# A change to a kernel

A Trainium2 kernel in raw Bass. Each change is traced through the code before it is run; then its result is given, and at the end why.

## The inputs

From the reference program:

~~~python
kernel_name = 'mk_lm_tower_d1_tok_ids1024_r4_9ceb83'
~~~

The reference program's inputs, by name, type and shape:

~~~text
x: int32 [8, 512]
L0_tok_W: float32 [50257, 256]
L0_tok_lora_A: float32 [8, 50257]
L0_tok_lora_B: float32 [256, 8]
L0_attn_W_Q: float32 [16, 256, 1]
L0_attn_W_K: float32 [16, 256, 1]
L0_attn_W_V: float32 [16, 256, 64]
L0_attn_W_O: float32 [256, 64, 16]
L0_ffn_W: float32 [256, 256]
L0_ffn_b: float32 [256]
L0_ffn_lora_down: float32 [4, 100]
L0_ffn_lora_up: float32 [50, 4]
L0_ffn_down_aux: float32 [100, 256]
L0_ffn_up_aux: float32 [256, 50]
~~~

## The kernel

This version passes the check below. Parts that the changes do not touch are left out, as marked.

~~~python
from contextlib import ExitStack
import concourse.bass as bass
from concourse import mybir
F32 = mybir.dt.float32
F32R = mybir.dt.float32r
I32 = mybir.dt.int32
ALU = mybir.AluOpType
ACT = mybir.ActivationFunctionType
P = 128
BATCHES = 8
C = 4
T = C * P
D = 256
KD = D // P
H = 16
E = 64
HE = H * E
PAIRS = HE // P
G = 4
HG = H // G
FEAT = 2
R = 8
COPIES = 4
QKV = HE + 2 * H
THIRD = QKV // 3
VLAST = HE - 2 * THIRD
ROW = D + R
LN_EPS = 1e-5
DEN_EPS = 1e-6
LORA_SCALE = 16.0 / 8.0
QUARTER_PI = 3.141592653589793 / 4
FACTORS = 4
N_THIRDS = 3 * C
C_CAUSAL, C_ONES, C_IDENT = 0, P, 2 * P
C_LO_K, C_LO_Q, C_HEAD, C_HALFPI = 3 * P, 3 * P + 1, 3 * P + 2, 3 * P + 2 + HG
C_EPS, C_POWER = C_HALFPI + 1, C_HALFPI + 2
N_CONST = C_POWER + 1
AHEAD = [(0, 3), (1, 1), (1, 2), (1, 3), (2, 1), (2, 2), (2, 3), (3, 1), (3, 3)]
class Batch:
    def __init__(self, fixed, reg=None):
        self.fixed, self.reg = fixed, reg
        self.parity = fixed % 2
    def __add__(self, n):
        return Batch(self.fixed + n, self.reg)
    def times(self, n, k=0):
        v = self.fixed * n + k
        return v if self.reg is None else self.reg * (2 * n) + v
def third(b, n):
    if b.reg is None and b.fixed == 0:
        return (n, 2) if n < C else ((n - C) // 2, (n - C) % 2)
    return n // 3, n % 3
def done(b, per, k):
    return b.times(per, k)
def done_parity(b, per, k):
    v = (b.fixed // 2) * per + k
    return v if b.reg is None else b.reg * per + v
def tower(nc, idx, table, wqkv, wo, wff, ld_t, lu_t, da, ua_t, lb_t, bias, consts, out):
    with ExitStack() as ctx:
        def sb(name, shape, dt=F32):
            return ctx.enter_context(nc.sbuf_tensor(name, shape, dt))
        def sem(name):
            return ctx.enter_context(nc.semaphore(name))
# ... lines 63 to 68 left out
        wqkv_hi, wqkv_lo = (sb(f"wqkv_{n}", [P, KD, QKV], F32R) for n in ("hi", "lo"))
        wo_hi, wo_lo = (sb(f"wo_{n}", [P, PAIRS, D], F32R) for n in ("hi", "lo"))
        wff_hi, wff_lo = (sb(f"wff_{n}", [P, KD, D], F32R) for n in ("hi", "lo"))
        lb_stack = sb("lb_stack", [P, D], F32R)
        bias_sb = sb("bias_sb", [P, D])
# ... lines 74 to 76 left out
        h1 = sb("h1", [P, 2, C, D])
        h2 = sb("h2", [P, C, D])
        y1, y2 = sb("y1", [P, C, D]), sb("y2", [P, C, D])
        y1_hi, y1_lo = (sb(f"y1_{n}", [P, KD, T], F32R) for n in ("hi", "lo"))
        y2_hi, y2_lo = (sb(f"y2_{n}", [P, KD, T], F32R) for n in ("hi", "lo"))
# ... lines 82 to 85 left out
        V = sb("V", [P, C, HE])
# ... lines 87 to 101 left out
        at_hi, at_lo = (sb(f"at_{n}", [P, PAIRS, C, P], F32R) for n in ("hi", "lo"))
        outb = sb("outb", [P, 2, C, D])
        raw_qkv = V[:, :, :].rearrange("p c n -> p (c n)")[:, 0:KD * QKV].rearrange("p (k n) -> p k n", k=KD)
        raw_wo = outb[:, :, :, :].rearrange("p a c n -> p (a c) n")
        raw_ff = sb("raw_ff", [P, KD, D])[:, :, :]
        raw_da, raw_ua, raw_ld, raw_lu = (h2[:, i, :] for i in range(4))
        raw_lb, low1, low2, lb2 = (y2[:, i, :] for i in range(4))
        ps = ctx.enter_context(nc.psum_tensor("ps", [P, 8, 512], F32))
        heads_ps = ps[:, 0:2, :].rearrange("p a (b t) -> p (a b) t", t=P)
        proj_ps = [ps[:, 4 - i, :].rearrange("p (c n) -> p c n", n=D) for i in range(2)]
        def third_ps(n):
            return ps[:, 3 + (1 + n) % 2, 0:THIRD]
# ... lines 114 to 116 left out
        s_cst, s_idx, s_wqkv, s_wo, s_lb, s_factors, s_ff, s_bias = (
            sem(n) for n in ("cst_loaded", "idx_loaded", "wqkv_loaded", "wo_loaded", "lora_b_loaded",
                             "low_rank_loaded", "wff_loaded", "bias_loaded"))
        s_zero, s_gzero, s_low, s_whi, s_wdone, s_lb2, s_lbhi = (
            sem(n) for n in ("zeros_ready", "group_zeros_ready", "low_rank_mm", "w_hi_ready", "w_ready", "lb2_ready", "lb_hi_ready"))
        s_lowc, s_wff, s_lbs = sem("low_rank_copied"), sem("wff_whole"), sem("lb_stack_ready")
        s_idxc = sem("idx_copied")
        s_gather = [sem(f"gathered{i}") for i in range(2)]
        s_arep, s_atp, s_ahi, s_ast, s_lora, s_h1 = (
            sem(n) for n in ("a_rep_ready", "a_turned", "a_hi_ready", "a_stack_ready", "lora_mm", "h1_ready"))
# ... lines 127 to 129 left out
        s_rstd = [sem(f"ln{i}_rstd") for i in (1, 2)]
        s_y = [sem(f"y{i}_ready") for i in (1, 2)]
        s_ytp = [sem(f"y{i}_turned") for i in (1, 2)]
        s_yhi = [sem(f"y{i}_hi_ready") for i in (1, 2)]
# ... lines 134 to 145 left out
        s_keep = sem("h1_kept")
        s_omm, s_h2, s_h2b, s_ffmm, s_out = (
            sem(n) for n in ("proj_mm", "h2_ready", "h2_bias_added", "ffn_mm", "out_ready"))
        s_stored = [sem(f"stored{i}") for i in range(2)]
        def iterations(eng, run):
            run(Batch(0), True, False)
            with eng.Fori(0, (BATCHES - 2) // 2) as i:
                run(Batch(1, i), False, False)
                run(Batch(2, i), False, False)
            run(Batch(BATCHES - 1), False, True)
        def added(b, pairs):
            return done(b, 2, pairs + 2)
        block = ctx.enter_context(nc.Block())
        @block.sync
        def _(sp):
            for i in range(2):
                sp.sem_inc(s_stored[i], 16)
            sp.dma_start(idx_sb[:, :], idx).then_inc(s_idx, 16)
            for dst, src in ((raw_ld, ld_t), (raw_da, da), (raw_lu, lu_t), (raw_ua, ua_t)):
                sp.dma_start(dst[0:src.shape[0], 0:src.shape[1]], src).then_inc(s_factors, 16)
            sp.wait_ge(s_zero, 1)
            for c in range(COPIES):
                sp.dma_start(raw_lb[R * c:R * (c + 1), :], lb_t).then_inc(s_lb, 16)
            sp.dma_start(raw_ff, wff.rearrange("(k p) n -> p k n", p=P)).then_inc(s_ff, 16)
            sp.dma_start(bias_sb[:, :], bias.partition_broadcast(P)).then_inc(s_bias, 16)
            def store(b):
                sp.wait_ge(s_out, added(b, 2))
                rows = out[bass.ds(b.times(T), T), :].rearrange("(c p) n -> p c n", p=P)
                sp.dma_start(rows, outb[:, b.parity, :, :]).then_inc(s_stored[b.parity], 16)
            def run(b, first, last):
                if not first:
                    store(b + -1)
            iterations(sp, run)
            e = Batch(BATCHES - 1)
            for pair in range(2):
                sp.wait_ge(s_out, added(e, pair + 1))
                first_row = e.fixed * T + 2 * pair * P
                rows = out[first_row:first_row + 2 * P, :].rearrange("(c p) n -> p c n", p=P)
                sp.dma_start(rows, outb[:, e.parity, 2 * pair:2 * pair + 2, :]).then_inc(s_stored[e.parity], 16)
            for i in range(2):
                sp.wait_ge(s_stored[i], 16 * (BATCHES // 2 + 1 + i))
        @block.gpsimd
        def _(pool):
            def gather(b, fresh=False):
                if not fresh:
                    pool.wait_ge(s_h1, done(b + -2, 2, 2))
                nc.gpsimd.tensor_copy(idx_cur[:, b.parity, :], idx_sb[:, bass.ds(b.times(C), C)]).then_inc(s_idxc, 1)
                pool.wait_ge(s_idxc, done(b, 1, 1))
                nc.gpsimd.tensor_tensor(idx_seen[:, :], idx_cur[:, b.parity, :], idx_cur[:, b.parity, :], ALU.add)
                for c in range(C):
                    pool.indirect_dma_start(
                        out=emb[:, b.parity, c, :], out_offset=None, in_=table,
                        in_offset=bass.IndirectOffsetOnAxis(ap=idx_cur[:, b.parity, c:c + 1], axis=0),
                    ).then_inc(s_gather[b.parity], 16)
            def add_bias(b):
                pool.wait_ge(s_h2, done(b, 2, 2))
                pool.wait_ge(s_stored[b.parity], done_parity(b, 16, 16))
                nc.gpsimd.tensor_tensor(outb[:, b.parity, :, :], h2[:, :, :],
                                        bias_sb[:, :].unsqueeze(1).to_broadcast([P, C, D]),
                                        ALU.add).then_inc(s_h2b, 1)
            def norm_rstd(which, b, pair):
                pool.wait_ge(s_mv[which], done(b, 2, pair + 1))
                c = slice(2 * pair, 2 * pair + 2)
                cols = [cst[:, i:i + 1].to_broadcast([P, 2]) for i in (C_EPS, C_POWER)]
                nc.gpsimd.tensor_tensor(ln_ve[which][:, c], ln_mv[which][:, c, 1], cols[0],
                                        ALU.add).then_inc(s_ve[which], 1)
                pool.wait_ge(s_ve[which], done(b, 2, pair + 1))
                nc.gpsimd.tensor_tensor(ln_rstd[which][:, c], ln_ve[which][:, c], cols[1],
                                        ALU.pow).then_inc(s_rstd[which], 1)
            pool.wait_ge(s_idx, 16)
            b0 = Batch(0)
            gather(b0, fresh=True)
            for x in (k_group, q_group):
                last = nc.gpsimd.memset(x[:, :, :].bitcast(F32), 0.0)
            last.then_inc(s_gzero, 1)
            pool.wait_ge(s_bias, 16)
            pool.wait_ge(s_cst, 16)
            norm_rstd(0, b0, 0)
            norm_rstd(0, b0, 1)
            def run(b, first, last):
                prev, nxt = b + -1, b + 1
                if not last:
                    gather(nxt, fresh=first)
                if not last:
                    norm_rstd(0, nxt, 0)
                    norm_rstd(0, nxt, 1)
                if not first:
                    norm_rstd(1, prev, 0)
                    norm_rstd(1, prev, 1)
                    add_bias(prev)
            iterations(pool, run)
            e = Batch(BATCHES - 1)
            norm_rstd(1, e, 0)
            norm_rstd(1, e, 1)
            add_bias(e)
        @block.tensor
        def _(pe):
            def mm(*args, **kw):
                return nc.tensor.matmul(*args, skip_group_check=True, **kw)
            def split_mm(dst, lhs, rhs, slabs):
                n = 0
                for k in range(slabs):
                    for x, w in ((0, 0), (1, 0), (0, 1)):
                        last = mm(dst, lhs(x, k), rhs(w, k), start=(n == 0), stop=(n == 3 * slabs - 1))
                        n += 1
                return last
            def low_rank():
                pe.wait_ge(s_factors, 16 * FACTORS)
                mm(misc[0:4, 0:D], raw_ld[0:100, 0:4], raw_da[0:100, :], start=True, stop=True).then_inc(s_low, 1)
                pe.wait_ge(s_lowc, 1)
                mm(misc[0:50, 0:D], raw_lu[0:4, 0:50], low1[0:4, :], start=True, stop=True).then_inc(s_low, 1)
                pe.wait_ge(s_lowc, 2)
                for k in range(KD):
                    last = mm(misc_pair[:, k, :], low2[0:50, k * P:(k + 1) * P], raw_ua[0:50, :],
                              start=(k == 0), stop=True)
                last.then_inc(s_low, 1)
            def turn(src):
                for c in range(C):
                    last = nc.tensor.transpose(misc[:, c * P:(c + 1) * P], src(c), ident)
                return last
            def turn_a(b):
                pe.wait_ge(s_arep, done(b, 1, 1))
                turn(lambda c: a_rep[:, c, :]).then_inc(s_atp, 1)
            def lora(b, pair):
                pe.wait_ge(s_ast, done(b, 1, 1))
                for i in range(2):
                    t = (2 * pair + i) * P
                    last = mm(misc_pair[:, i, :], a_stack[:, t:t + P], lb_stack[:, :], start=(i == 0), stop=True)
                last.then_inc(s_lora, 1)
            def turn_y(which, y, b, pair):
                pe.wait_ge(s_y[which], done(b, 2, pair + 1))
                for i in range(2):
                    for k in range(KD):
                        j = k * 2 + i
                        last = nc.tensor.transpose(misc[:, j * P:(j + 1) * P], y[:, 2 * pair + i, k * P:(k + 1) * P],
                                                   ident)
                last.then_inc(s_ytp[which], 1)
            def qkv(b, n):
# ... lines 284 to 291 left out
                elif b.reg is not None or b.fixed > 0:
                    pe.wait_ge(s_h2, done(b + -2, 2, n + 1))
                split_mm(third_ps(n), lambda x, k: parts[x][:, k, c * P:(c + 1) * P],
                         lambda x, k: w[x][:, k, j * THIRD:(j + 1) * THIRD], KD).then_inc(s_vmm, 1)
            def out_proj(b, c, halves=(0, 1)):
                if b.reg is None and b.fixed == 0 and c == 0:
                    pe.wait_ge(s_wdone, 3)
                parts, w = (at_hi, at_lo), (wo_hi, wo_lo)
                dst = proj_ps[c // 2][:, c % 2, :]
                for half in halves:
                    pe.wait_ge(s_atlo, done(b, 2 * C, 2 * c + half + 1))
                    if c % 2 == 0 and half == 0:
                        if b.reg is not None or b.fixed < BATCHES - 1:
                            pe.wait_ge(s_vev, done(b + 1, N_THIRDS, N_THIRDS - 1 + c // 2))
                        else:
                            pe.wait_ge(s_h2, done(b + -1, 2, c // 2 + 1))
                    slabs = PAIRS // 2
                    for k in range(half * slabs, (half + 1) * slabs):
                        for x, v in ((0, 0), (1, 0), (0, 1)):
                            last = mm(dst, parts[x][:, k, c, :], w[v][:, k, :], start=(k == 0 and x + v == 0),
                                      stop=(k == PAIRS - 1 and v == 1))
                    if c % 2 == 1 and half == 1:
                        last.then_inc(s_omm, 1)
            def k_sums(b):
                pe.wait_ge(s_fk, done(b, 1, 1))
                mm(misc[:, 0:C * H * FEAT], causal, fk[:, :, :].rearrange("p c n -> p (c n)"), start=True, stop=False)
                n = H * FEAT
                for c in range(C - 1):
                    later = C - 1 - c
                    last = mm(misc[:, (c + 1) * n:C * n].rearrange("p (c n) -> p c n", n=n), ones,
                              fk[:, c, :].unsqueeze(1).to_broadcast([P, later, n]), start=False, stop=(c == C - 2))
                last.then_inc(s_cumk, 1)
            def turn_k(b):
                pe.wait_ge(s_krep, done(b, 1, 1))
                turn(lambda c: k_rep[:, c, :]).then_inc(s_ktp, 1)
            def turn_q(b):
                pe.wait_ge(s_qrep, done(b, 1, 1))
                turn(lambda c: q_rep[:, c, :]).then_inc(s_qtp, 1)
            def weights(b, c, g):
                n = c * G + g
                if n == 0:
                    pe.wait_ge(s_kgrp, done(b, 1, 1))
                    pe.wait_ge(s_qhead, done(b, 1, 1))
                if n >= 2:
                    pe.wait_ge(s_wts, done(b, C * G, n - 1))
                mm(ps[:, 5 + n % 2, :].rearrange("p (h t) -> p h t", t=P), k_group[:, g, c * P:(c + 1) * P],
                   q_head[:, :, c * P:(c + 1) * P], start=True, stop=True).then_inc(s_wmm, 1)
            def cross(b, c, half):
                if c > 0:
                    pe.wait_ge(s_atlo, done(b, 2 * C, 2 * c - 1 + half))
                    if half == 0:
                        pe.wait_ge(s_st, done(b, C - 1, c))
                    if (c, half) == (1, 0):
                        pe.wait_ge(s_qgrp, done(b, 1, 1))
                    for i in range(4 * half, 4 * half + 4):
                        mm(heads_ps[:, i, :], st[:, (i % 2) * P:(i % 2 + 1) * P],
                           q_group[:, i // 2, c * P:(c + 1) * P], start=(i % 4 == 0), stop=False)
                elif b.reg is not None or b.fixed > 0:
                    pe.wait_ge(s_atlo, done(b + -1, 2 * C, 2 * C - 1 + half))
            def state(b, c):
                if c > 0:
                    pe.wait_ge(s_stm, done(b, C - 1, c))
                for g in range(G):
                    last = mm(state_ps[32 * g:32 * (g + 1), :], k_rep[:, c, 32 * g:32 * (g + 1)],
                              V[:, c, g * HG * E:(g + 1) * HG * E], start=(c == 0), stop=True,
                              tile_position=(0, 32 * g))
                last.then_inc(s_stmm, 1)
            def attend(b, c, g):
                pe.wait_ge(s_wts, done(b, C * G, c * G + g + 1))
                for h in range(g * HG, (g + 1) * HG):
                    half = slice(64 * (h % 2), 64 * (h % 2) + 64)
                    opens = c == 0 and h % 8 < 2
                    last = mm(heads_ps[half, h // 2, :], V[:, c, h * E:(h + 1) * E], wts[:, c % 2, h, :],
                              start=opens, stop=(h % 8 >= 6))
                last.then_inc(s_at, 1)
            def ffn(b, pair):
                parts, w = (y2_hi, y2_lo), (wff_hi, wff_lo)
                pe.wait_ge(s_ylo[1], done(b, 2, pair + 1))
                for i in range(2):
                    t = (2 * pair + i) * P
                    last = split_mm(misc_pair[:, i, :], lambda x, k: parts[x][:, k, t:t + P],
                                    lambda x, k: w[x][:, k, :], KD)
                last.then_inc(s_ffmm, 1)
            misc_read = []
            def with_misc(step, *args, until):
                if misc_read:
                    pe.wait_ge(*misc_read.pop())
                step(*args)
                misc_read.append(until)
            def do_turn_a(b):
                with_misc(turn_a, b, until=(s_ast, done(b, 1, 1)))
            def do_lora(b, pair):
                with_misc(lora, b, pair, until=(s_h1, done(b, 2, pair + 1)))
            def do_turn_y(which, y, b, pair):
                with_misc(turn_y, which, y, b, pair, until=(s_ylo[which], done(b, 2, pair + 1)))
            def do_ffn(b, pair):
                with_misc(ffn, b, pair, until=(s_out, added(b, pair + 1)))
            with_misc(low_rank, until=(s_wff, 1))
            pe.wait_ge(s_cst, 16)
            b0 = Batch(0)
            do_turn_a(b0)
            pe.wait_ge(s_lbs, 1)
            for pair in range(2):
                do_lora(b0, pair)
            for pair in range(2):
                do_turn_y(0, y1, b0, pair)
            pe.wait_ge(s_wdone, 1)
            for n in range(C):
                qkv(b0, n)
            def between(b, c, g, first, last):
                prev, nxt = b + -1, b + 1
                if not last:
                    if (c, g) == (1, 0):
                        do_turn_y(0, y1, nxt, 1)
                    if (c, g) in AHEAD:
                        qkv(nxt, AHEAD.index((c, g)))
                if not first:
                    if (c, g) == (2, 0):
                        do_turn_y(1, y2, prev, 0)
                    if (c, g) == (2, 2):
                        do_turn_y(1, y2, prev, 1)
                    if (c, g) == (3, 0):
                        do_ffn(prev, 0)
                    if (c, g) == (3, 2):
                        do_ffn(prev, 1)
                if last:
                    if c > 0 and g == 3:
                        out_proj(b, c - 1)
                    if (c, g) == (3, 3):
                        do_turn_y(1, y2, b, 0)
            def run(b, first, last):
                prev, nxt = b + -1, b + 1
                def step(i):
                    if first:
                        qkv(b, C + i)
                    else:
                        out_proj(prev, i // 2, (i % 2,))
                if not first:
                    qkv(b, N_THIRDS - 3)
                    misc_read.append((s_out, added(b + -2, 2)))
                if not last:
                    do_turn_a(nxt)
                if not first:
                    qkv(b, N_THIRDS - 2)
                    qkv(b, N_THIRDS - 1)
                step(0)
                if not last:
                    do_lora(nxt, 0)
                step(1)
                with_misc(k_sums, b, until=(s_prod, done(b, 1, 1)))
                step(2)
                with_misc(turn_k, b, until=(s_kmix, done(b, 1, 1)))
                step(3)
                with_misc(turn_q, b, until=(s_qmix, done(b, 1, 1)))
                step(4)
                step(5)
                if not last:
                    do_turn_y(0, y1, nxt, 0)
                step(6)
                if not last:
                    do_lora(nxt, 1)
                weights(b, 0, 0)
                weights(b, 0, 1)
                step(7)
                if first:
                    pe.wait_ge(s_vev, N_THIRDS)
                for c in range(C):
                    cross(b, c, 0)
                    for g in range(G):
                        if g < 2:
                            weights(b, c, g + 2)
                        elif c < C - 1:
                            weights(b, c + 1, g - 2)
                        attend(b, c, g)
                        if g == 1:
                            cross(b, c, 1)
                            if c < C - 1:
                                state(b, c)
                        between(b, c, g, first, last)
                if not last:
                    misc_read.clear()
            iterations(pe, run)
            e = Batch(BATCHES - 1)
            out_proj(e, C - 1)
            do_ffn(e, 0)
            do_turn_y(1, y2, e, 1)
            do_ffn(e, 1)
        @block.scalar
        def _(act):
            def copy(dst, src):
                return nc.scalar.activation(dst, src, ACT.Copy)
            def v_copy(b, n):
                act.wait_ge(s_vmm, done(b, N_THIRDS, n + 1))
                c, j = third(b, n)
                src = third_ps(n)
                if j < 2:
                    copy(V[:, c, j * THIRD:(j + 1) * THIRD], src).then_inc(s_vev, 1)
                else:
                    copy(V[:, c, 2 * THIRD:HE], src[:, 0:VLAST])
                    nc.scalar.activation(th[:, c, :], src[:, VLAST:THIRD], ACT.Tanh).then_inc(s_vev, 1)
            def features(b):
                th_whole = C if b.reg is None and b.fixed == 0 else N_THIRDS
                act.wait_ge(s_vev, done(b, N_THIRDS, th_whole))
                for f, ready, o in ((fk, s_fk, H), (fq, s_fq, 0)):
                    pairs = f[:, :, :].rearrange("p c (h f) -> p c h f", f=FEAT)
                    nc.scalar.activation(pairs[:, :, :, 0], th[:, :, o:o + H], ACT.Sin, scale=QUARTER_PI,
                                         bias=cst[:, C_HALFPI:C_HALFPI + 1])
                    nc.scalar.activation(pairs[:, :, :, 1], th[:, :, o:o + H], ACT.Sin,
                                         scale=QUARTER_PI).then_inc(ready, 1)
            def hi_of_misc(turned, ready, mixed_before):
                act.wait_ge(*turned)
                if mixed_before is not None:
                    act.wait_ge(*mixed_before)
                copy(round_hi[:, :], misc).then_inc(ready, 1)
            def k_groups(b):
                act.wait_ge(s_kmix, done(b, 1, 1))
                act.wait_ge(s_gzero, 1)
                for g in range(G):
                    rows = slice(32 * g, 32 * (g + 1))
                    last = copy(k_group[rows, g, :], k_mix[rows, :])
                last.then_inc(s_kgrp, 1)
            def q_groups(b):
                act.wait_ge(s_qmix, done(b, 1, 1))
                for g in range(G):
                    rows = slice(32 * g, 32 * (g + 1))
                    last = copy(q_group[rows, g, :], q_mix[rows, :])
                last.then_inc(s_qgrp, 1)
            def keep(b, first):
                if not first:
                    act.wait_ge(s_h2b, done(b + -1, 1, 1))
                copy(h2[:, :, :], h1[:, b.parity, :, :]).then_inc(s_keep, 1)
            def y_hi(which, hi, b, pair):
                act.wait_ge(s_ytp[which], done(b, 2, pair + 1))
                copy(hi[:, :, 2 * pair * P:2 * (pair + 1) * P], misc.rearrange("p (k t) -> p k t", k=KD))\
                    .then_inc(s_yhi[which], 1)
            def state_hi(b, c):
                act.wait_ge(s_stm, done(b, C - 1, c + 1))
                copy(st_hi[:, :], st_mask[:, :, :].rearrange("p h e -> p (h e)")).then_inc(s_sthi, 1)
            def heads_hi(b, c, half):
                act.wait_ge(s_at, done(b, C * G, c * G + 2 * half + 2))
                i = slice(4 * half, 4 * half + 4)
                copy(at_hi[:, i, c, :], heads_ps[:, i, :]).then_inc(s_athi, 1)
            act.dma_start(cst[:, :], consts).then_inc(s_cst, 16)
            act.wait_ge(s_factors, 16 * FACTORS)
            act.dma_start(raw_qkv, wqkv.rearrange("(k p) n -> p k n", p=P)).then_inc(s_wqkv, 16)
            act.dma_start(raw_wo, wo.rearrange("(k p) n -> p k n", p=P)).then_inc(s_wo, 16)
            act.wait_ge(s_cst, 16)
            nc.scalar.activation(rden[:, 0:1], cst[:, 0:1], ACT.Silu)
            act.wait_ge(s_low, 1)
            copy(low1[0:4, :], misc[0:4, 0:D]).then_inc(s_lowc, 1)
            act.wait_ge(s_low, 2)
            copy(low2[0:50, :], misc[0:50, 0:D]).then_inc(s_lowc, 1)
            act.wait_ge(s_lb2, 1)
            copy(round_hi[:, 0:D], lb2).then_inc(s_lbhi, 1)
            act.wait_ge(s_wqkv, 16)
            copy(wqkv_hi[:, :, :], raw_qkv).then_inc(s_whi, 1)
            b0 = Batch(0)
            hi_of_misc((s_atp, 1), s_ahi, (s_lbs, 1))
            act.wait_ge(s_wo, 16)
            copy(wo_hi[:, :, :], raw_wo).then_inc(s_whi, 1)
            y_hi(0, y1_hi, b0, 0)
            y_hi(0, y1_hi, b0, 1)
            act.wait_ge(s_wdone, 1)
            for n in range(C):
                v_copy(b0, n)
            act.wait_ge(s_wff, 1)
            copy(wff_hi[:, :, :], raw_ff).then_inc(s_whi, 1)
            def run(b, first, last):
                prev, nxt = b + -1, b + 1
                def left(*steps):
                    if first:
                        for i in steps:
                            v_copy(b, C + i)
                if not first:
                    v_copy(b, N_THIRDS - 3)
                if not last:
                    hi_of_misc((s_atp, done(nxt, 1, 1)), s_ahi, None)
                if not first:
                    v_copy(b, N_THIRDS - 2)
                    v_copy(b, N_THIRDS - 1)
                features(b)
                left(0, 1, 2)
                hi_of_misc((s_ktp, done(b, 1, 1)), s_khi, (s_ast, done(nxt if not last else b, 1, 1)))
                left(3)
                hi_of_misc((s_qtp, done(b, 1, 1)), s_qhi, (s_kmix, done(b, 1, 1)))
                left(4)
                k_groups(b)
                left(5)
                if not last:
                    y_hi(0, y1_hi, nxt, 0)
                left(6)
                q_groups(b)
                left(7)
                for c in range(C):
                    def ahead(*groups):
                        if not last:
                            for n, place in enumerate(AHEAD):
                                if place[0] == c and place[1] in groups:
                                    v_copy(nxt, n)
                    if c == 1 and not last:
                        y_hi(0, y1_hi, nxt, 1)
                    if c == 2 and not first:
                        y_hi(1, y2_hi, prev, 0)
                    heads_hi(b, c, 0)
                    if c < C - 1:
                        state_hi(b, c)
                    ahead(1, 2)
                    if c == 2 and not first:
                        y_hi(1, y2_hi, prev, 1)
                    if c == 2 and last:
                        keep(b, first)
                    heads_hi(b, c, 1)
                    ahead(3)
                    if c == 2 and not last:
                        keep(b, first)
                if last:
                    y_hi(1, y2_hi, b, 0)
            iterations(act, run)
            y_hi(1, y2_hi, Batch(BATCHES - 1), 1)
        @block.vector
        def _(dve):
            tt = nc.vector.tensor_tensor
            def stack(dst, hi, whole, lo_rows):
                return nc.vector.scalar_tensor_tensor(dst, hi.bitcast(F32), lo_rows, whole, ALU.mult, ALU.add)
            def a_copies(b):
                dve.wait_ge(s_gather[b.parity], done_parity(b, 16 * C, 16 * C))
                nc.vector.tensor_copy(
                    a_rep[:, :, 0:COPIES * R].rearrange("p c (n r) -> p c n r", r=R),
                    emb[:, b.parity, :, D:ROW].unsqueeze(2).to_broadcast([P, C, COPIES, R])).then_inc(s_arep, 1)
            def a_to_stack(b):
                dve.wait_ge(s_ahi, done(b, 1, 1))
                stack(a_stack[:, :], round_hi[:, :], misc, lo_k).then_inc(s_ast, 1)
            def add_lora(b, pair):
                dve.wait_ge(s_lora, done(b, 2, pair + 1))
                if b.reg is not None or b.fixed >= 2:
                    dve.wait_ge(s_keep, done(b + -2, 1, 1))
                tt(h1[:, b.parity, 2 * pair:2 * pair + 2, :], emb[:, b.parity, 2 * pair:2 * pair + 2, 0:D],
                   misc_pair, ALU.add).then_inc(s_h1, 1)
            def norm_stats(which, x, ready, b, pair):
                dve.wait_ge(*ready)
                tiles = range(2 * pair, 2 * pair + 2)
                for c in tiles:
                    last = nc.vector.bn_stats(ln[which][:, c, :], x[:, c, :])
                last.then_inc(s_stats[which], 1)
                dve.wait_ge(s_cst, 16)
                dve.wait_ge(s_stats[which], done(b, 2, pair + 1))
                for c in tiles:
                    last = nc.vector.bn_aggr(ln_mv[which][:, c, :], ln[which][:, c, :])
                last.then_inc(s_mv[which], 1)
            def norm_apply(which, x, y, b, pair):
                dve.wait_ge(s_rstd[which], done(b, 2, pair + 1))
                for c in range(2 * pair, 2 * pair + 2):
                    last = nc.vector.tensor_scalar(y[:, c, :], x[:, c, :], ln_mv[which][:, c, 0:1],
                                                   ln_rstd[which][:, c:c + 1], ALU.subtract, ALU.mult)
                last.then_inc(s_y[which], 1)
            def y_lo(which, hi, lo, b, pair):
                dve.wait_ge(s_yhi[which], done(b, 2, pair + 1))
                t = slice(2 * pair * P, 2 * (pair + 1) * P)
                tt(lo[:, :, t], misc.rearrange("p (k t) -> p k t", k=KD), hi[:, :, t].bitcast(F32),
                   ALU.subtract).then_inc(s_ylo[which], 1)
            def k_copies(b):
                dve.wait_ge(s_fk, done(b, 1, 1))
                nc.vector.tensor_copy(
                    k_rep[:, :, :].rearrange("p c (g n x) -> p (c g) n x", g=G, n=COPIES),
                    fk[:, :, :].rearrange("p c (g x) -> p (c g) x", g=G).unsqueeze(2)
                    .to_broadcast([P, C * G, COPIES, HG * FEAT])).then_inc(s_krep, 1)
            def q_over_den(b):
                dve.wait_ge(s_fq, done(b, 1, 1))
                dve.wait_ge(s_cumk, done(b, 1, 1))
                flat = lambda x: x[:, :, :].rearrange("p c n -> p (c n)")
                tt(flat(prod), flat(fq), misc[:, 0:C * H * FEAT], ALU.mult).then_inc(s_prod, 1)
                dve.wait_ge(s_prod, done(b, 1, 1))
                pairs = flat(prod).rearrange("p (n f) -> p n f", f=FEAT)
# ... lines 665 to 669 left out
                tt(flat(fqn).rearrange("p (n f) -> p n f", f=FEAT), flat(fq).rearrange("p (n f) -> p n f", f=FEAT),
                   rden[:, :].unsqueeze(2).to_broadcast([P, C * H, FEAT]), ALU.mult).then_inc(s_fqn, 1)
                dve.wait_ge(s_fqn, done(b, 1, 1))
                nc.vector.tensor_copy(
                    q_rep[:, :, :].rearrange("p c (g n x) -> p (c g) n x", g=G, n=COPIES),
                    fqn[:, :, :].rearrange("p c (g x) -> p (c g) x", g=G).unsqueeze(2)
                    .to_broadcast([P, C * G, COPIES, HG * FEAT])).then_inc(s_qrep, 1)
            def k_to_mix(b, first):
                dve.wait_ge(s_khi, done(b, 1, 1))
                if not first:
                    dve.wait_ge(s_kgrp, done(b + -1, 1, 1))
                stack(k_mix[:, :], round_hi[:, :], misc, lo_k).then_inc(s_kmix, 1)
            def q_to_mix(b, first):
                dve.wait_ge(s_qhi, done(b, 1, 1))
                if not first:
                    dve.wait_ge(s_qgrp, done(b + -1, 1, 1))
                stack(q_mix[:, :], round_hi[:, :], misc, lo_q).then_inc(s_qmix, 1)
            def q_heads(b):
                dve.wait_ge(s_qmix, done(b, 1, 1))
                for h in range(HG):
                    last = nc.vector.tensor_scalar(q_head[:, h, :], q_mix[:, :], cst[:, C_HEAD + h:C_HEAD + h + 1],
                                                   None, ALU.mult)
                last.then_inc(s_qhead, 1)
            def add_attention(b, pair):
                dve.wait_ge(s_omm, done(b, 2, pair + 1))
                dve.wait_ge(s_keep, done(b, 1, 1))
                h = h2[:, 2 * pair:2 * pair + 2, :]
                tt(h, h, proj_ps[pair], ALU.add).then_inc(s_h2, 1)
            def mask(b, c, g):
                n = c * G + g
                dve.wait_ge(s_wmm, done(b, C * G, n + 1))
                if c >= 2:
                    dve.wait_ge(s_at, done(b, C * G, n - 2 * G + 1))
                tt(wts[:, c % 2, g * HG:(g + 1) * HG, :], ps[:, 5 + n % 2, :].rearrange("p (h t) -> p h t", t=P),
                   causal.unsqueeze(1).to_broadcast([P, HG, P]), ALU.mult).then_inc(s_wts, 1)
            def mask_state(b, c):
                dve.wait_ge(s_stmm, done(b, C - 1, c + 1))
                tt(st_mask[:, :, :], state_ps.rearrange("p (h e) -> p h e", e=E),
                   cst[:, C_HEAD:C_HEAD + HG].unsqueeze(2).to_broadcast([P, HG, E]), ALU.mult).then_inc(s_stm, 1)
            def state_to_stack(b, c):
                dve.wait_ge(s_sthi, done(b, C - 1, c + 1))
                stack(st[:, :], st_hi[:, :], st_mask[:, :, :].rearrange("p h e -> p (h e)"), lo_k).then_inc(s_st, 1)
            def heads_lo(b, c, half):
                dve.wait_ge(s_athi, done(b, 2 * C, 2 * c + half + 1))
                i = slice(4 * half, 4 * half + 4)
                tt(at_lo[:, i, c, :], heads_ps[:, i, :], at_hi[:, i, c, :].bitcast(F32), ALU.subtract)\
                    .then_inc(s_atlo, 1)
            def add_ffn(b, pair):
                dve.wait_ge(s_ffmm, done(b, 2, pair + 1))
                if pair == 0:
                    dve.wait_ge(s_h2b, done(b, 1, 1))
                o = outb[:, b.parity, 2 * pair:2 * pair + 2, :]
                tt(o, o, misc_pair, ALU.add).then_inc(s_out, 1)
            nc.vector.sem_inc(s_out, 2)
            nc.vector.memset(raw_lb, 0.0).then_inc(s_zero, 1)
            nc.vector.memset(a_rep[:, :, :], 0.0).then_inc(s_zero, 1)
            b0 = Batch(0)
            dve.wait_ge(s_lb, 16 * COPIES)
            nc.vector.tensor_scalar(lb2, raw_lb, LORA_SCALE, None, ALU.mult).then_inc(s_lb2, 1)
            dve.wait_ge(s_ff, 16)
            dve.wait_ge(s_low, 3)
            tt(raw_ff, raw_ff, misc_pair, ALU.add).then_inc(s_wff, 1)
            dve.wait_ge(s_cst, 16)
            dve.wait_ge(s_lbhi, 1)
            stack(lb_stack[:, :], round_hi[:, 0:D], lb2, lo_q).then_inc(s_lbs, 1)
            dve.wait_ge(s_zero, 2)
            a_copies(b0)
            a_to_stack(b0)
            def weight_lo(n, lo, whole, hi):
                dve.wait_ge(s_whi, n)
                tt(lo[:, :, :], whole, hi[:, :, :].bitcast(F32), ALU.subtract).then_inc(s_wdone, 1)
            for pair in range(2):
                add_lora(b0, pair)
                norm_stats(0, h1[:, 0, :, :], (s_h1, pair + 1), b0, pair)
            for pair in range(2):
                norm_apply(0, h1[:, 0, :, :], y1, b0, pair)
            y_lo(0, y1_hi, y1_lo, b0, 0)
            weight_lo(1, wqkv_lo, raw_qkv, wqkv_hi)
            y_lo(0, y1_hi, y1_lo, b0, 1)
            weight_lo(2, wo_lo, raw_wo, wo_hi)
            weight_lo(3, wff_lo, raw_ff, wff_hi)
            def run(b, first, last):
                prev, nxt = b + -1, b + 1
                x1 = h1[:, nxt.parity, :, :]
                def stats(which, pair):
                    if which == 0 and not last:
                        norm_stats(0, x1, (s_h1, done(nxt, 2, pair + 1)), nxt, pair)
                    if which == 1 and not first:
                        norm_stats(1, h2, (s_h2, done(prev, 2, pair + 1)), prev, pair)
                def apply(which, pair):
                    if which == 0 and not last:
                        norm_apply(0, x1, y1, nxt, pair)
                    if which == 1 and not first:
                        norm_apply(1, h2, y2, prev, pair)
                def lo(which, pair):
                    if which == 0 and not last:
                        y_lo(0, y1_hi, y1_lo, nxt, pair)
                    if which == 1 and not first:
                        y_lo(1, y2_hi, y2_lo, prev, pair)
                if not last:
                    a_copies(nxt)
                    a_to_stack(nxt)
                k_copies(b)
                if not last:
                    add_lora(nxt, 0)
                stats(0, 0)
                q_over_den(b)
                k_to_mix(b, first)
                apply(0, 0)
                if not first:
                    add_attention(prev, 0)
                q_to_mix(b, first)
                q_heads(b)
                lo(0, 0)
                if not last:
                    add_lora(nxt, 1)
                mask(b, 0, 0)
                mask(b, 0, 1)
                stats(0, 1)
                for c in range(C):
                    mask(b, c, 2)
                    if c == 0 and not first:
                        add_attention(prev, 1)
                    mask(b, c, 3)
                    if c < C - 1:
                        mask_state(b, c)
                    if c == 1:
                        lo(0, 1)
                    if c == 2:
                        lo(1, 0)
                    if c == 3 and not first:
                        add_ffn(prev, 0)
                    heads_lo(b, c, 0)
                    if c < C - 1:
                        state_to_stack(b, c)
                        if c == 2:
                            apply(1, 1)
                        mask(b, c + 1, 0)
                        if c == 0:
                            apply(0, 1)
                        mask(b, c + 1, 1)
                    if c == 2:
                        lo(1, 1)
                    if c == 3 and not first:
                        add_ffn(prev, 1)
                    if c == 3 and last:
                        add_attention(b, 0)
                        norm_stats(1, h2, (s_h2, done(b, 2, 1)), b, 0)
                    heads_lo(b, c, 1)
                    if c == 0:
                        stats(1, 0)
                        stats(1, 1)
                    if c == 1:
                        apply(1, 0)
                    if c == 3 and last:
                        norm_apply(1, h2, y2, b, 0)
                if last:
                    y_lo(1, y2_hi, y2_lo, b, 0)
            iterations(dve, run)
            e = Batch(BATCHES - 1)
            add_attention(e, 1)
            norm_stats(1, h2, (s_h2, done(e, 2, 2)), e, 1)
            norm_apply(1, h2, y2, e, 1)
            add_ffn(e, 0)
            y_lo(1, y2_hi, y2_lo, e, 1)
            add_ffn(e, 1)
def constants():
# ... lines 837 to 841 left out
    a[:, C_IDENT:C_IDENT + P] = np.eye(P)
    copy = row // (HG * FEAT) % COPIES
    a[:, C_LO_K] = -1.0 * (copy >= 2)
    a[:, C_LO_Q] = -1.0 * (copy % 2)
    for h in range(HG):
        a[:, C_HEAD + h] = row // FEAT % HG == h
# ... lines 848 to 851 left out
def kernel(x, L0_tok_W, L0_tok_lora_A, L0_tok_lora_B, L0_attn_W_Q, L0_attn_W_K, L0_attn_W_V, L0_attn_W_O,
# ... lines 853 to 856 left out
    layout = {
        "idx": np.asarray(x).reshape(BATCHES * C, P).T,
        "table": np.concatenate([np.asarray(L0_tok_W), np.asarray(L0_tok_lora_A).T], axis=1),
        "wqkv": np.concatenate([np.asarray(L0_attn_W_V).transpose(1, 0, 2).reshape(D, HE),
                                np.asarray(L0_attn_W_Q)[:, :, 0].T, np.asarray(L0_attn_W_K)[:, :, 0].T], axis=1),
        "wo": np.asarray(L0_attn_W_O).transpose(2, 1, 0).reshape(HE, D),
        "wff": np.asarray(L0_ffn_W).T,
        "ld_t": np.asarray(L0_ffn_lora_down).T,
# ... lines 865 to 873 left out
    for name, a in layout.items():
        a = np.ascontiguousarray(a)
        arrays[f"in_{name}"] = a
        args.append(nc.dram_tensor(f"in_{name}", a.shape, mybir.dt.from_np(a.dtype), kind="ExternalInput").ap())
    args.append(nc.dram_tensor("out_h", (BATCHES * T, D), F32, kind="ExternalOutput").ap())
# ... lines 879 to 882 left out
~~~

## The check

Each version is built for the chip and then run in the instruction-level simulator with its race detector on. The run must end, and the outputs must be finite and agree with the reference within bounds. A version can fail by a data race, a semaphore race, a deadlock, NaN or inf, wrong values, a read of memory that it has not written, or a refusal by the build. The simulator fills memory that was never written with NaN and refuses most reads of bytes that still belong to an earlier tile.

## Change 1, to the kernel above

~~~diff
--- before.py
+++ after.py
@@ -168,6 +168,8 @@
                 sp.dma_start(raw_lb[R * c:R * (c + 1), :], lb_t).then_inc(s_lb, 16)
             sp.dma_start(raw_ff, wff.rearrange("(k p) n -> p k n", p=P)).then_inc(s_ff, 16)
             sp.dma_start(bias_sb[:, :], bias.partition_broadcast(P)).then_inc(s_bias, 16)
+            sp.wait_ge(s_gather[0], 16 * C)
+            sp.dma_start(raw_wo, wo.rearrange("(k p) n -> p k n", p=P)).then_inc(s_wo, 16)
             def store(b):
                 sp.wait_ge(s_out, added(b, 2))
                 rows = out[bass.ds(b.times(T), T), :].rearrange("(c p) n -> p c n", p=P)
@@ -197,11 +199,13 @@
                         out=emb[:, b.parity, c, :], out_offset=None, in_=table,
                         in_offset=bass.IndirectOffsetOnAxis(ap=idx_cur[:, b.parity, c:c + 1], axis=0),
                     ).then_inc(s_gather[b.parity], 16)
-            def add_bias(b):
-                pool.wait_ge(s_h2, done(b, 2, 2))
-                pool.wait_ge(s_stored[b.parity], done_parity(b, 16, 16))
-                nc.gpsimd.tensor_tensor(outb[:, b.parity, :, :], h2[:, :, :],
-                                        bias_sb[:, :].unsqueeze(1).to_broadcast([P, C, D]),
+            def add_bias(b, pair):
+                pool.wait_ge(s_h2, done(b, 2, pair + 1))
+                if pair == 0:
+                    pool.wait_ge(s_stored[b.parity], done_parity(b, 16, 16))
+                c = slice(2 * pair, 2 * pair + 2)
+                nc.gpsimd.tensor_tensor(outb[:, b.parity, c, :], h2[:, c, :],
+                                        bias_sb[:, :].unsqueeze(1).to_broadcast([P, 2, D]),
                                         ALU.add).then_inc(s_h2b, 1)
             def norm_rstd(which, b, pair):
                 pool.wait_ge(s_mv[which], done(b, 2, pair + 1))
@@ -232,12 +236,13 @@
                 if not first:
                     norm_rstd(1, prev, 0)
                     norm_rstd(1, prev, 1)
-                    add_bias(prev)
+                    add_bias(prev, 0)
+                    add_bias(prev, 1)
             iterations(pool, run)
             e = Batch(BATCHES - 1)
-            norm_rstd(1, e, 0)
-            norm_rstd(1, e, 1)
-            add_bias(e)
+            for pair in range(2):
+                norm_rstd(1, e, pair)
+                add_bias(e, pair)
         @block.tensor
         def _(pe):
             def mm(*args, **kw):
@@ -408,15 +413,17 @@
                 if not first:
                     if (c, g) == (2, 0):
                         do_turn_y(1, y2, prev, 0)
-                    if (c, g) == (2, 2):
+                    if (c, g) == (2, 2) and not last:
                         do_turn_y(1, y2, prev, 1)
                     if (c, g) == (3, 0):
                         do_ffn(prev, 0)
                     if (c, g) == (3, 2):
                         do_ffn(prev, 1)
                 if last:
-                    if c > 0 and g == 3:
-                        out_proj(b, c - 1)
+                    if c > 0 and g % 2 == 1:
+                        out_proj(b, c - 1, (g // 2,))
+                    if (c, g) == (2, 3):
+                        do_turn_y(1, y2, prev, 1)
                     if (c, g) == (3, 3):
                         do_turn_y(1, y2, b, 0)
             def run(b, first, last):
@@ -447,27 +454,30 @@
                 step(5)
                 if not last:
                     do_turn_y(0, y1, nxt, 0)
-                step(6)
-                if not last:
-                    do_lora(nxt, 1)
                 weights(b, 0, 0)
                 weights(b, 0, 1)
+                step(6)
+                if not last:
+                    do_lora(nxt, 1)
                 step(7)
                 if first:
                     pe.wait_ge(s_vev, N_THIRDS)
                 for c in range(C):
                     cross(b, c, 0)
-                    for g in range(G):
-                        if g < 2:
-                            weights(b, c, g + 2)
-                        elif c < C - 1:
-                            weights(b, c + 1, g - 2)
-                        attend(b, c, g)
-                        if g == 1:
+                    for half in range(2):
+                        for i in range(2):
+                            if half == 0:
+                                weights(b, c, 2 + i)
+                            elif c < C - 1:
+                                weights(b, c + 1, i)
+                        between(b, c, 2 * half, first, last)
+                        for g in (2 * half, 2 * half + 1):
+                            attend(b, c, g)
+                        if half == 0:
                             cross(b, c, 1)
                             if c < C - 1:
                                 state(b, c)
-                        between(b, c, g, first, last)
+                        between(b, c, 2 * half + 1, first, last)
                 if not last:
                     misc_read.clear()
             iterations(pe, run)
@@ -518,7 +528,8 @@
                 last.then_inc(s_qgrp, 1)
             def keep(b, first):
                 if not first:
-                    act.wait_ge(s_h2b, done(b + -1, 1, 1))
+                    act.wait_ge(s_h2b, done(b + -1, 2, 2))
+                    act.wait_ge(s_y[1], done(b + -1, 2, 2))
                 copy(h2[:, :, :], h1[:, b.parity, :, :]).then_inc(s_keep, 1)
             def y_hi(which, hi, b, pair):
                 act.wait_ge(s_ytp[which], done(b, 2, pair + 1))
@@ -534,7 +545,6 @@
             act.dma_start(cst[:, :], consts).then_inc(s_cst, 16)
             act.wait_ge(s_factors, 16 * FACTORS)
             act.dma_start(raw_qkv, wqkv.rearrange("(k p) n -> p k n", p=P)).then_inc(s_wqkv, 16)
-            act.dma_start(raw_wo, wo.rearrange("(k p) n -> p k n", p=P)).then_inc(s_wo, 16)
             act.wait_ge(s_cst, 16)
             nc.scalar.activation(rden[:, 0:1], cst[:, 0:1], ACT.Silu)
             act.wait_ge(s_low, 1)
@@ -547,15 +557,11 @@
             copy(wqkv_hi[:, :, :], raw_qkv).then_inc(s_whi, 1)
             b0 = Batch(0)
             hi_of_misc((s_atp, 1), s_ahi, (s_lbs, 1))
-            act.wait_ge(s_wo, 16)
-            copy(wo_hi[:, :, :], raw_wo).then_inc(s_whi, 1)
             y_hi(0, y1_hi, b0, 0)
             y_hi(0, y1_hi, b0, 1)
             act.wait_ge(s_wdone, 1)
             for n in range(C):
                 v_copy(b0, n)
-            act.wait_ge(s_wff, 1)
-            copy(wff_hi[:, :, :], raw_ff).then_inc(s_whi, 1)
             def run(b, first, last):
                 prev, nxt = b + -1, b + 1
                 def left(*steps):
@@ -574,11 +580,13 @@
                 hi_of_misc((s_ktp, done(b, 1, 1)), s_khi, (s_ast, done(nxt if not last else b, 1, 1)))
                 left(3)
                 hi_of_misc((s_qtp, done(b, 1, 1)), s_qhi, (s_kmix, done(b, 1, 1)))
-                left(4)
-                k_groups(b)
-                left(5)
+                left(4, 5)
+                if not first:
+                    k_groups(b)
                 if not last:
                     y_hi(0, y1_hi, nxt, 0)
+                if first:
+                    k_groups(b)
                 left(6)
                 q_groups(b)
                 left(7)
@@ -596,12 +604,19 @@
                     if c < C - 1:
                         state_hi(b, c)
                     ahead(1, 2)
-                    if c == 2 and not first:
+                    if c == 2 and not first and not last:
                         y_hi(1, y2_hi, prev, 1)
                     if c == 2 and last:
                         keep(b, first)
                     heads_hi(b, c, 1)
                     ahead(3)
+                    if c == 2 and last:
+                        y_hi(1, y2_hi, prev, 1)
+                    if c == 1 and first:
+                        act.wait_ge(s_wo, 16)
+                        copy(wo_hi[:, :, :], raw_wo).then_inc(s_whi, 1)
+                        act.wait_ge(s_wff, 1)
+                        copy(wff_hi[:, :, :], raw_ff).then_inc(s_whi, 1)
                     if c == 2 and not last:
                         keep(b, first)
                 if last:
@@ -716,8 +731,7 @@
                     .then_inc(s_atlo, 1)
             def add_ffn(b, pair):
                 dve.wait_ge(s_ffmm, done(b, 2, pair + 1))
-                if pair == 0:
-                    dve.wait_ge(s_h2b, done(b, 1, 1))
+                dve.wait_ge(s_h2b, done(b, 2, pair + 1))
                 o = outb[:, b.parity, 2 * pair:2 * pair + 2, :]
                 tt(o, o, misc_pair, ALU.add).then_inc(s_out, 1)
             nc.vector.sem_inc(s_out, 2)
@@ -732,22 +746,21 @@
             dve.wait_ge(s_cst, 16)
             dve.wait_ge(s_lbhi, 1)
             stack(lb_stack[:, :], round_hi[:, 0:D], lb2, lo_q).then_inc(s_lbs, 1)
+            def weight_lo(n, lo, whole, hi):
+                dve.wait_ge(s_whi, n)
+                tt(lo[:, :, :], whole, hi[:, :, :].bitcast(F32), ALU.subtract).then_inc(s_wdone, 1)
+            weight_lo(1, wqkv_lo, raw_qkv, wqkv_hi)
             dve.wait_ge(s_zero, 2)
             a_copies(b0)
             a_to_stack(b0)
-            def weight_lo(n, lo, whole, hi):
-                dve.wait_ge(s_whi, n)
-                tt(lo[:, :, :], whole, hi[:, :, :].bitcast(F32), ALU.subtract).then_inc(s_wdone, 1)
-            for pair in range(2):
-                add_lora(b0, pair)
-                norm_stats(0, h1[:, 0, :, :], (s_h1, pair + 1), b0, pair)
-            for pair in range(2):
-                norm_apply(0, h1[:, 0, :, :], y1, b0, pair)
+            add_lora(b0, 0)
+            norm_stats(0, h1[:, 0, :, :], (s_h1, 1), b0, 0)
+            add_lora(b0, 1)
+            norm_apply(0, h1[:, 0, :, :], y1, b0, 0)
+            norm_stats(0, h1[:, 0, :, :], (s_h1, 2), b0, 1)
             y_lo(0, y1_hi, y1_lo, b0, 0)
-            weight_lo(1, wqkv_lo, raw_qkv, wqkv_hi)
+            norm_apply(0, h1[:, 0, :, :], y1, b0, 1)
             y_lo(0, y1_hi, y1_lo, b0, 1)
-            weight_lo(2, wo_lo, raw_wo, wo_hi)
-            weight_lo(3, wff_lo, raw_ff, wff_hi)
             def run(b, first, last):
                 prev, nxt = b + -1, b + 1
                 x1 = h1[:, nxt.parity, :, :]
@@ -780,11 +793,11 @@
                     add_attention(prev, 0)
                 q_to_mix(b, first)
                 q_heads(b)
-                lo(0, 0)
-                if not last:
-                    add_lora(nxt, 1)
                 mask(b, 0, 0)
                 mask(b, 0, 1)
+                lo(0, 0)
+                if not last:
+                    add_lora(nxt, 1)
                 stats(0, 1)
                 for c in range(C):
                     mask(b, c, 2)
@@ -808,7 +821,7 @@
                         if c == 0:
                             apply(0, 1)
                         mask(b, c + 1, 1)
-                    if c == 2:
+                    if c == 2 and not last:
                         lo(1, 1)
                     if c == 3 and not first:
                         add_ffn(prev, 1)
@@ -816,6 +829,11 @@
                         add_attention(b, 0)
                         norm_stats(1, h2, (s_h2, done(b, 2, 1)), b, 0)
                     heads_lo(b, c, 1)
+                    if c == 2 and last:
+                        lo(1, 1)
+                    if c == 2 and first:
+                        weight_lo(2, wo_lo, raw_wo, wo_hi)
+                        weight_lo(3, wff_lo, raw_ff, wff_hi)
                     if c == 0:
                         stats(1, 0)
                         stats(1, 1)
~~~

### Trace

1. Hunks in order.
- SP: `raw_wo` DMA arrives from ACT's queue, behind `s_gather[0]` ≥ 64.
- Pool: `add_bias` split by pair; `s_h2b` goes from 1 to 2 per batch; the last batch interleaves it with `norm_rstd`.
- PE `between`: the last batch moves turn_y(prev,1) to (2,3) and splits `out_proj` into halves.
- PE `run`: weights 0 and 1 before step 6; inside c, weights in pairs, even `between` calls before the attends.
- ACT: `keep` waits change; wo/wff copies move to first, c=1; k_groups/y_hi reorder; last y_hi(prev,1) later.
- DVE: `add_ffn` wait; wqkv weight_lo earlier, the other two at first, c=2; start-up reordered; masks 0,1 before lo(0,0); last lo(1,1) later.

2. Does anything overwrite `raw_wo` before its late readers? It aliases both parities of `outb`. Readers are ACT's wo_hi copy (run 0, c=1) and weight_lo(2) (run 0, c=2). The first writer is add_bias(0,0), behind `s_h2` ≥ 1. That comes from add_attention(0,0), behind `s_omm` ≥ 1, behind out_proj(0,...), whose first call has `pe.wait_ge(s_wdone, 3)`. Both readers precede that count, since weight_lo waits `s_whi` 2 and 3. Nothing writes `outb` before the DMA. Closed.

3. Can SP's new wait stall or be met wrongly? Four gathers give 64. gather(2) also counts there, but waits `s_h1` ≥ 2, which follows DVE's own wait for 64. So the first 64 belong to batch 0. The bias DMA that Pool needs is issued before this wait. ACT takes `s_wo` ≥ 16 only after it. No cycle.

4. `raw_qkv` lies in V. weight_lo(1) now follows the `s_lbs` stack and waits `s_whi` ≥ 1. ACT produces that after `s_lbhi`, without needing a_to_stack. V's first writers still wait `s_wdone` ≥ 1. `raw_ff` is a separate tensor; `do_ffn` first runs after out_proj's wait of 3.

5. Start-up on DVE: add_lora 0, stats 0, add_lora 1, apply 0, stats 1, y_lo 0, apply 1, y_lo 1. PE issues lora 0, lora 1 (misc behind `s_h1` 1), turn_y 0 (behind `s_h1` 2 and `s_y` 1), turn_y 1 (behind `s_ylo` 1 and `s_y` 2). y_lo 0 needs only turn_y 0 and y_hi 0; apply 1 then releases turn_y 1. Pool's rstd 0 needs only `s_mv` 1. This order runs through.

6. `s_h2b` counts: add_bias(b,p) brings 2b+p+1. `add_ffn` waits `done(b, 2, pair + 1)`, the same number. keep(b) waits 2(b-1)+2 = 2b: 2 for b=1, 14 for b=7. Pair 1 needs no separate stored wait, as Pool waited at pair 0. For batch 7 that is 64: initial 16 plus batches 1, 3, 5. Slices are [P,2,D] on all operands, in SBUF, legal for Pool.

7. Does `keep` overwrite h2 while norm_apply(prev,1) reads it? In the last batch y_hi(prev,1) no longer precedes it, but `act.wait_ge(s_y[1], done(b + -1, 2, 2))` covers the read. Can that wait hang? DVE reaches apply(1,1) after lo(1,0), heads_lo(2,0) and state_to_stack(2). ACT has already issued y_hi(prev,0), heads_hi(2,0) and state_hi(2). No circle.

8. Run 0 around step 5. PE: steps 4, 5, turn_y(1,0), weights 0, 1, step 6, lora(1,1), step 7. ACT: v_copy for steps 4 and 5, y_hi, k_groups, v_copy 6, q_groups, v_copy 7. turn_y needs `s_qmix` and apply(0,0), both already reachable. weights 0 needs `s_kgrp`, which ACT gives after y_hi, and `s_qhead`. Step 6 is issued only then, and ACT's v_copy 6 stands behind k_groups. lora(1,1) waits `s_ylo` from lo(0,0), on DVE now behind masks 0 and 1, whose weights PE issued earlier. In a middle run k_groups precedes y_hi; steps 6 and 7 need only earlier batch products.

9. weights pairs: n waits for mask n-2. Banks are 5+n%2. In chunk c, n=4c+4 and 4c+5 wait masks 4c+2 and 4c+3. DVE before mask 4c+3 has heads_lo(c-1,1), for which attend(c-1,3) was issued. Tail work at c=0 and c=1 (stats, apply(1,0)) needs only Pool and finished h2. Mask 4c+3 at c≥2 needs attend n-8, long issued. wts slots for c<2 are written only after this batch's weights matmul, which PE places behind every attend of the prior batch; the Trainium skill's TensorE page says matmuls complete in program order.

10. Even `between` calls before attends. (1,0): turn_y(nxt,1) needs apply(0,1), which stands before mask(1,1), already waited for by weights(1,3). (2,0): apply(1,0) follows heads_lo(1,1), whose attends are issued. (2,2) in a middle batch: qkv 5 is issued first, so ACT's `ahead(1, 2)` clears; then turn_y(prev,1) waits lo(1,0) and apply(1,1), needing attend(2,1), state(2) and weights already issued. (3,0): ffn waits lo(1,1); (3,2): waits add_ffn(prev,0), which precedes heads_lo(3,0) and follows mask(3,3). Neither depends on attends still ahead. qkv's left-out waits cannot be fully checked, but the bank predecessor of qkv 5, v_copy 3, sits in ACT's c=1.

11. V reuse: v_copy(nxt,0) stands after heads_hi(0,1), so all chunk 0 attends and state(0) have finished. Entries 3 and 6 stand likewise after heads_hi(1,1) and heads_hi(2,1).

12. Last batch `out_proj`: halves 0 and 1 at g=1 and 3 for chunks 0 to 2; chunk 3 after. Half 0 waits `s_atlo` 2c'+1, half 1 2c'+2, both satisfied by then. Do split halves lose partial sums? `start` is on k=0 only. Between halves PE writes heads, weight, state or misc regions; no qkv is issued as `not last` guards it. The two columns of bank 4 are opened in sequence, the first complete before the second clears bits. Bank 4 waits add_attention(6,0), bank 3 waits add_attention(6,1).

13. Last turn_y(prev,1) at (2,3): ACT reads it after heads_hi(2,1), DVE after heads_lo(2,1), and ffn(prev,0) waits that `s_ylo`. At (3,3) turn_y(7,0) waits add_ffn(6,1) and apply(7,0); Pool's rstd for it precedes its add_bias. The tail norm_rstd(7,1) stands behind add_bias(7,0), whose `s_h2` is already given. No stall.

14. Weighing: no fault remains. The riskiest new access is the prolonged residence of `raw_wo` in `outb`, closed by `pe.wait_ge(s_wdone, 3)` ahead of any `s_h2`; next is `keep`, closed by its `s_y[1]` wait. The forecast is that the version passes; some doubt rests on the omitted qkv waits.

Verdict before the run: it passes the check (chance of passing: 89 in 100).

### Result

The version passed the check.

## Why change 1 passed

A near version failed with a data race:

~~~text
RaceCondition: Single-core race (core 0)
READ(h2) without proper synchronization with prior op WRITE(h2) which is Activation instruction #379, but this READ is only synchronized with Activation instructions through #378.
Prior Instruction I-2752 : ACT Activation wait:S[h2_bias_added]>=14 out=[dt.float32@h2_set:[[1024, 128], [1, 1024]]] in=[dt.float32@h1_set+1024:[[2048, 128], [1, 1024]], 0, 1, 0] func=ActivationFunctionType.Copy  update:S[h1_kept]++1
[cut]
~~~

From that version to this one:

~~~diff
--- before.py
+++ after.py
@@ -530,4 +530,5 @@
                 if not first:
                     act.wait_ge(s_h2b, done(b + -1, 2, 2))
+                    act.wait_ge(s_y[1], done(b + -1, 2, 2))
                 copy(h2[:, :, :], h1[:, b.parity, :, :]).then_inc(s_keep, 1)
             def y_hi(which, hi, b, pair):
~~~

The easiest place to break is `keep`, which overwrites all of `h2` while the Vector engine may still be reading it in `norm_apply(1, h2, y2, prev, 1)`. In the passing kernel `y_hi(1, y2_hi, prev, 1)` stood before `keep` on ACT. It waits for `s_ytp[1]`, which PE raises only after `s_y[1]`, so the read was finished. The change keeps that order in middle batches. In the last batch it moves both the turn and this `y_hi` later, so `keep` comes first.

The `s_h2b` wait does not replace that order. Pool's `add_bias(6, 1)` shares no wait with `norm_apply`, so the count of 14 can arrive while `apply(1, 1)` is still to come. The near version's message shows such a write: the ACT copy with `wait:S[h2_bias_added]>=14`, reading `h1_set+1024`, which is `keep` of batch 7. The unordered reader is cut off and is likely that `norm_apply` for batch 6, pair 1.

The only line that differs, `act.wait_ge(s_y[1], done(b + -1, 2, 2))`, waits for 14 there, the increment carried by the pair's last `tensor_scalar`. Pair 0 was already covered by `y_hi(1, y2_hi, prev, 0)`. The rule, from code and message: an overwrite needs an ordering with every reader of the buffer. No chip run is shown.

The trace in hindsight. The forecast was right. Step 7 decided it: it saw that in the last batch "y_hi(prev,1) no longer precedes it", named the added `s_y[1]` wait as the cover and checked that this wait cannot hang. Steps 2, 4 and 14 lean on a wait that is never issued: `pe.wait_ge(s_wdone, 3)` stands under `b.reg is None and b.fixed == 0`, but batch 0 reaches `out_proj` only as `prev` of `Batch(1, i)`, whose `reg` is not None. What orders those accesses is the Vector engine's own program: `weight_lo(2, ...)` and `weight_lo(3, ...)`, which wait for ACT's copies through `s_whi`, stand in run 0, ahead of the `add_attention(prev, 0)` of the next run that first raises `s_h2`. The conclusions of these steps hold, their stated reason does not. Step 14 ranked `raw_wo` in `outb` above `keep`; both are closed by printed lines, though `raw_wo` not by the one it named. Step 10 admitted that the waits inside `qkv` are left out, and the last step kept some doubt for them. The pass settles that doubt for the simulator's check. It also bears out the no-stall findings of steps 3, 7, 8, 9, 10 and 13.

To carry over. When a consumer step such as `y_hi` is moved behind an overwrite on its own engine, list every reader that its wait had covered indirectly, and check that the overwrite now waits for each of them, in the last iteration separately from the middle ones.
